# A change to a kernel

A Trainium2 kernel in Tile for eight cores. Each change is traced through the code before it is run; then its result is given, and at the end why.

## The inputs

From the reference program:

~~~python
kernel_name = 'mk_flamingo_gated_d2_seqx_r8_3512eb'
~~~

The reference program's inputs, by name, type and shape, before any split over the cores:

~~~text
x: bfloat16 [16, 128, 128]
ctx_1024: bfloat16 [16, 128, 128]
g_xattn: bfloat16 [2]
g_ffn: bfloat16 [2]
L0_xattn_w_q: bfloat16 [128, 128]
L0_xattn_b_q: bfloat16 [128]
L0_xattn_w_k: bfloat16 [128, 128]
L0_xattn_b_k: bfloat16 [128]
L0_xattn_w_v: bfloat16 [128, 128]
L0_xattn_b_v: bfloat16 [128]
L0_xattn_w_o: bfloat16 [128, 128]
L0_xattn_b_o: bfloat16 [128]
L0_ffn_gate_w: bfloat16 [128, 64]
L0_ffn_shared_gate_w: bfloat16 [128, 1]
L0_ffn_shared_gate_up_w: bfloat16 [128, 512]
L0_ffn_shared_down_w: bfloat16 [256, 128]
L0_ffn_expert_gate_up_w: bfloat16 [64, 128, 128]
L0_ffn_expert_down_w: bfloat16 [64, 64, 128]
L1_xattn_Wq: bfloat16 [128, 128]
L1_xattn_bq: bfloat16 [128]
L1_xattn_Wk: bfloat16 [128, 128]
L1_xattn_bk: bfloat16 [128]
L1_xattn_Wv: bfloat16 [128, 128]
L1_xattn_bv: bfloat16 [128]
L1_xattn_Wo: bfloat16 [128, 128]
L1_xattn_bo: bfloat16 [128]
L1_ffn_W: bfloat16 [128, 128]
L1_ffn_b: bfloat16 [128]
L1_ffn_V_r: bfloat16 [128, 32]
L1_ffn_C: bfloat16 [128, 32]
~~~

## The kernel

This version passes the check below.

~~~python
import numpy as np
import ml_dtypes
import concourse.bass as bass
import concourse.tile as tile
from concourse import mybir
BF = mybir.dt.bfloat16
F32 = mybir.dt.float32
U32 = mybir.dt.uint32
AF = mybir.ActivationFunctionType
ALU = mybir.AluOpType
AX = mybir.AxisListType
EPS = 1e-5
CS = float(1.0 / np.sqrt(8.0))
B3 = ("core_a", "core_b", "hbm")
def input_shard_spec():
    return {"x": (B3, None, None), "ctx_1024": (B3, None, None)}
def _consts():
    ident = np.eye(128, dtype=np.float32)
    upper = np.triu(np.ones((128, 128), np.float32))
    ones = np.ones((128, 128), np.float32)
    head = (np.arange(128)[:, None] // 16 == np.arange(8)[None, :]).astype(np.float32)
    return np.concatenate([ident, upper, ones, head], axis=1)
def kernel(tc, ins, outs):
    nc = tc.nc
    out = outs[0]
    mm = nc.tensor.matmul
    pools = []
    def pool(cm):
        pools.append(cm)
        return cm.__enter__()
    const = pool(tc.sbuf_pool(name="const", bufs=1))
    work = pool(tc.sbuf_pool(name="work", bufs=2))
    psum = pool(tc.psum_pool(name="psum", bufs=2))
    def ps(shape, dt, tag, name):
        return psum.tile(shape, dt, tag=tag, bufs={"s": 2, "t": 2, "m": 4}[tag], name=name)
    cf = _consts()
    consts_d = nc.inline_tensor(cf.astype(ml_dtypes.bfloat16), name="k_consts")
    rank_np = -(np.arange(8)[None, :] < np.arange(8)[:, None]).astype(np.float32)
    rank_d = nc.inline_tensor(rank_np, name="k_rank")
    def load(eng, name, shape, src):
        t = const.tile(shape, BF, name=name)
        eng.dma_start(out=t[:], in_=src)
        return t
    x = load(nc.sync, "x", [128, 2, 128], ins["x"].rearrange("b s d -> s b d"))
    cst = load(nc.scalar, "cst", [128, cf.shape[1]], consts_d[:])
    ctxt = load(nc.sync, "ctxt", [128, 2, 128], ins["ctx_1024"].rearrange("b s d -> s b d"))
    ident = cst[:, 0:128]
    upper_ones = cst[:, 128:384]
    headm = cst[:, 384:392]
    names = [dict(zip("qkvo", ("w_q", "w_k", "w_v", "w_o"))), dict(zip("qkvo", ("Wq", "Wk", "Wv", "Wo")))]
    bnames = [dict(zip("qkvo", ("b_q", "b_k", "b_v", "b_o"))), dict(zip("qkvo", ("bq", "bk", "bv", "bo")))]
    W = {}
    rows = {}
    brow = const.tile([1, 4, 128], BF, name="brow")
    def loadw(eng, n, l):
        W[n, l] = load(eng, f"w{n}{l}", [128, 128], ins[f"L{l}_xattn_{names[l][n]}"][:, :])
    def loadb(eng, n, l):
        src = ins[f"L{l}_xattn_{bnames[l][n]}"][:]
        if n in "qk":
            k = "qk".index(n) + 2 * l
            eng.dma_start(out=brow[:, k, :], in_=src.unsqueeze(0))
            rows[n, l] = brow[:, k, :]
        else:
            rows[n, l] = load(eng, f"b{n}{l}", [128, 128], src.partition_broadcast(128))
    loadw(nc.gpsimd, "k", 0)
    loadb(nc.gpsimd, "k", 0)
    loadw(nc.gpsimd, "q", 0)
    loadb(nc.gpsimd, "q", 0)
    gt = const.tile([128, 4], BF, name="gt")
    nc.sync.dma_start(out=gt[:, 0:2], in_=ins["g_xattn"][:].partition_broadcast(128))
    loadw(nc.sync, "v", 0)
    loadb(nc.sync, "v", 0)
    nc.sync.dma_start(out=gt[:, 2:4], in_=ins["g_ffn"][:].partition_broadcast(128))
    loadw(nc.sync, "o", 0)
    loadb(nc.sync, "o", 0)
    wg = const.tile([128, 65], BF, name="wg")
    nc.sync.dma_start(out=wg[:, 0:64], in_=ins["L0_ffn_gate_w"][:, :])
    nc.sync.dma_start(out=wg[:, 64:65], in_=ins["L0_ffn_shared_gate_w"][:, :])
    wgu = const.tile([128, 2, 64, 64], BF, name="wgu")
    def load_gu(c):
        for k2 in range(2):
            nc.sync.dma_start(
                out=wgu[:, k2, 16 * c : 16 * c + 16, :],
                in_=ins["L0_ffn_expert_gate_up_w"][16 * c : 16 * c + 16, :, 64 * k2 : 64 * k2 + 64].rearrange(
                    "e h f -> h e f"
                ),
            )
    for n in "kq":
        loadw(nc.sync, n, 1)
        loadb(nc.sync, n, 1)
    wsgu = load(nc.sync, "wsgu", [128, 512], ins["L0_ffn_shared_gate_up_w"][:, :])
    load_gu(0)
    load_gu(1)
    wsd = load(nc.sync, "wsd", [128, 2, 128], ins["L0_ffn_shared_down_w"].rearrange("(c p) h -> p c h", p=128))
    pid = nc.sync.partition_id()
    rmask = const.tile([64, 8], F32, name="rmask")
    nc.sync.dma_start(out=rmask[:], in_=rank_d[bass.ds(pid, 1), :].flatten().partition_broadcast(64))
    load_gu(2)
    for n in "vo":
        loadw(nc.sync, n, 1)
        loadb(nc.sync, n, 1)
    load_gu(3)
    wd = const.tile([128, 16, 2, 128], BF, name="wd")
    wdv = ins["L0_ffn_expert_down_w"].rearrange("(q e) (i r) h -> (e i) q (r h)", e=4, r=2)
    for c in range(2):
        nc.sync.dma_start(
            out=wd[:, 8 * c : 8 * c + 8].rearrange("p q r h -> p q (r h)"), in_=wdv[:, 8 * c : 8 * c + 8, :]
        )
    wf = load(nc.sync, "wf", [128, 128], ins["L1_ffn_W"][:, :])
    vr = load(nc.sync, "vr", [128, 32], ins["L1_ffn_V_r"][:, :])
    cr = load(nc.sync, "cr", [128, 32], ins["L1_ffn_C"][:, :])
    bf = load(nc.sync, "bf", [128, 128], ins["L1_ffn_b"][:].partition_broadcast(128))
    def ct(shape, dt, name):
        return const.tile(shape, dt, name=name)
    mhalf = ct([128, 2], F32, "mhalf")
    wpad = [ct([128, 2, 2, 8, 16], BF, f"wpad{l}") for l in range(2)]
    bpad = [ct([128, 2, 2, 8, 16], BF, f"bpad{l}") for l in range(2)]
    mpad = ct([128, 2, 2, 8, 16], BF, "mpad")
    v1 = [ct([128, 2, 16, 9], BF, f"v1_{l}") for l in range(2)]
    onesb = ct([128, 256], BF, "onesb")
    headm32 = ct([128, 8], F32, "headm32")
    identf = ct([128, 128], F32, "identf")
    wgf = ct([128, 65], F32, "wgf")
    tg = ct([128, 4], F32, "tg")
    tgbo = [ct([128, 128], F32, f"tgbo{l}") for l in range(2)]
    tgbf = ct([128, 128], F32, "tgbf")
    xp = ct([128, 2, 128], F32, "xp")
    x1 = ct([128, 2, 128], F32, "x1")
    x2 = ct([128, 2, 128], F32, "x2")
    x2p = ct([128, 2, 128], F32, "x2p")
    x3 = ct([128, 2, 128], F32, "x3")
    ctxT = ct([128, 256], BF, "ctxT")
    qT = [ct([128, 2, 2, 128], BF, f"qT{l}") for l in range(2)]
    kTm = [ct([128, 8, 2, 256], BF, f"kTm{l}") for l in range(2)]
    kTp = [ct([128, 2, 256], BF, f"kTp{l}") for l in range(2)]
    vec, act, pl_ = nc.vector, nc.scalar, nc.gpsimd
    flat = mpad[:].rearrange("p b g i d -> p (b g i d)")
    def zero(t):
        vec.memset(t[:].rearrange("p b g i d -> p (b g i d)").bitcast(U32), 0)
    def warm(n):
        for _ in range(n):
            pd = ps([128, 512], F32, "t", "pd")
            mm(pd[:], flat[:, 0:128], flat, start=True, stop=True)
    def stats(xt, mv, ve, name):
        st = work.tile([128, 6], F32, tag="st", bufs=4, name=f"st_{name}")
        vec.bn_stats(st[:], xt)
        vec.bn_aggr(mv, st[:])
        if ve is not None:
            vec.tensor_scalar(ve, mv[:, 1:2], EPS, None, ALU.add)
    def stat_tiles(name):
        return ct([128, 2, 2], F32, f"mv_{name}"), ct([128, 2], F32, f"ve_{name}"), ct([128, 2], F32, f"rs_{name}")
    def power(rs, ve, n):
        pl_.tensor_tensor(rs, ve, mhalf[:, 0:n], ALU.pow)
    def normed(xt, mv, rs, dt, name):
        xn = work.tile([128, 128], dt, tag=f"xn{'b' if dt == BF else 'f'}", bufs=4, name=f"xn_{name}")
        vec.tensor_scalar(xn[:], xt, mv[:, 0:1], rs, ALU.subtract, ALU.mult)
        return xn
    def tr(dst, src, tag="m", eng=None):
        pt = ps([src.shape[-1], 128], BF, tag, "pt")
        nc.tensor.transpose(pt[:], src, ident)
        if eng is vec:
            vec.tensor_copy(dst, pt[:])
        else:
            act.copy(dst, pt[:])
    def pad_row(l, n, eng):
        f = eng.copy if eng is act else eng.tensor_copy
        a = "qk".index(n)
        f(bpad[l][0:1, a, :, :, 0:8], rows[n, l].rearrange("p (g i d) -> p g i d", g=2, i=8))
    def pad_w(n):
        vec.tensor_copy(
            wpad[0][:, "qk".index(n), :, :, 0:8], W[n, 0][:].rearrange("p (g i d) -> p g i d", g=2, i=8)
        )
    def k_proj(l, g):
        pk = ps([128, 256], F32, "m", "pk")
        mm(pk[:], wpad[l][:, 1, g].rearrange("p i d -> p (i d)"), ctxT[:], start=True, stop=False)
        mm(pk[:], bpad[l][:, 1, g].rearrange("p i d -> p (i d)"), onesb[:], start=False, stop=True)
        return pk
    def v_proj(l, b):
        pv = ps([128, 16, 8], F32, "m", "pv")
        mm(pv[:], ctxT[:, 128 * b : 128 * b + 128], W["v", l][:], start=True, stop=True)
        vec.tensor_tensor(
            v1[l][:, b, :, 0:8], pv[:], rows["v", l][:].rearrange("p (h d) -> p h d", d=8), ALU.add
        )
    def q_proj(l, b, xn):
        xnT = work.tile([128, 128], BF, tag="xnT", bufs=2, name="xnT")
        tr(xnT[:], xn[:])
        for g in range(2):
            pq = ps([128, 128], F32, "m", "pq")
            mm(pq[:], wpad[l][:, 0, g].rearrange("p i d -> p (i d)"), xnT[:], start=True, stop=False)
            mm(pq[:], bpad[l][:, 0, g].rearrange("p i d -> p (i d)"), onesb[:, 0:128], start=False, stop=True)
            act.mul(qT[l][:, b, g, :], pq[:], CS)
    units = [(0, 0), (0, 1), (1, 0), (1, 1)]
    class Attn:
        def __init__(self, l, xres, xo):
            self.l, self.xres, self.xo = l, xres, xo
            self.po, self.qm, self.pT, self.sm = {}, {}, {}, {}
        def S(self, k):
            b, g = units[k // 2]
            hh = k % 2
            sm = ps([128, 4, 128], F32, "s", "sm")
            mm(
                sm[:],
                qT[self.l][:, b, g, :],
                kTm[self.l][:, 4 * hh : 4 * hh + 4, g, 128 * b : 128 * b + 128],
                start=True,
                stop=True,
            )
            self.sm[k] = sm
        def X(self, k):
            b, g = units[k // 2]
            hh = k % 2
            vec.tensor_reduce(mpad[:, b, g, 4 * hh : 4 * hh + 4, 8:9], self.sm[k][:], AX.X, ALU.max, negate=True)
        def M(self, u):
            b, g = units[u]
            pq = ps([128, 128], F32, "m", "pqm")
            mm(pq[:], ident, qT[self.l][:, b, g, :], start=True, stop=False)
            mm(pq[:], mpad[:, b, g].rearrange("p i d -> p (i d)"), ident, start=False, stop=True)
            self.qm[u] = work.tile([128, 128], BF, tag="qm", bufs=3, name="qm")
            act.copy(self.qm[u][:], pq[:])
        def T(self, k):
            b, g = units[k // 2]
            st = ps([128, 4, 128], F32, "t", "st")
            for i in range(4):
                mm(
                    st[:, i, :],
                    kTm[self.l][:, 4 * (k % 2) + i, g, 128 * b : 128 * b + 128],
                    self.qm[k // 2][:],
                    start=True,
                    stop=True,
                )
            self.pT[k] = work.tile([128, 4, 128], BF, tag="pT", bufs=3, name="pT")
            act.activation(self.pT[k][:], st[:], AF.Exp)
        def A(self, k):
            b, g = units[k // 2]
            if b not in self.po:
                self.po[b] = ps([128, 16, 9], F32, "m", f"po{b}")
            for i in range(4):
                h = 8 * g + 4 * (k % 2) + i
                mm(self.po[b][:, h, :], self.pT[k][:, i, :], v1[self.l][:, b, h, :], start=True, stop=True)
        def F(self, b):
            po = self.po[b]
            rc = work.tile([128, 16, 1], F32, tag="rc", name="rc")
            vec.reciprocal(rc[:], po[:, :, 8:9])
            self.on = work.tile([128, 16, 8], BF, tag="on", name="on")
            vec.tensor_tensor(self.on[:], po[:, :, 0:8], rc[:].to_broadcast([128, 16, 8]), ALU.mult)
        def G(self, b):
            oT = work.tile([128, 128], BF, tag="oT", name="oT")
            tr(oT[:], self.on[:].rearrange("p h d -> p (h d)"))
            self.pw = ps([128, 128], F32, "m", "pw")
            mm(self.pw[:], oT[:], W["o", self.l][:], start=True, stop=True)
        def R(self, b):
            l = self.l
            vec.scalar_tensor_tensor(self.xo[b], self.pw[:], tg[:, l : l + 1], self.xres[b], ALU.mult, ALU.add)
        def run(self, steps, extra=None):
            for step in steps.split():
                if step[0].islower():
                    extra[step]()
                else:
                    getattr(self, step[0])(int(step[1]))
    PIPE = "S0 S1 X0 X1 S2 M0 X2 S3 X3 S4 T0 T1 X4 S5 M1 A0 X5 S6 T2 A1 X6 S7 T3 M2 X7 A2 T4 A3 F0 T5 M3 A4 T6 G0 A5 T7 R0"
    E = mybir.EngineType
    order = tc.manual_schedule(engines={E.PE, E.DVE, E.Activation})
    order.__enter__()
    pl_.memset(mhalf[:], -0.5)
    pl_.memset(onesb[:], 1.0)
    pl_.memset(v1[0][:], 1.0)
    zero(mpad)
    zero(wpad[0])
    zero(bpad[0])
    vec.memset(bpad[0][0:1, 1, :, :, 8:9], 1.0)
    vec.tensor_copy(headm32[:], headm)
    warm(6)
    for b in range(2):
        tr(ctxT[:, 128 * b : 128 * b + 128], ctxt[:, b, :])
    mva, vea, rsa = stat_tiles("a0")
    for b in range(2):
        stats(x[:, b, :], mva[:, b], None, f"a0{b}")
    vec.tensor_scalar(vea[:], mva[:, :, 1], EPS, None, ALU.add)
    power(rsa[:], vea[:], 2)
    pad_w("k")
    pad_row(0, "k", act)
    pad_row(0, "q", act)
    warm(1)
    pk = [k_proj(0, g) for g in range(2)]
    act.copy(kTp[0][:, 0, :], pk[0][:])
    xn = [normed(x[:, b, :], mva[:, b], rsa[:, b : b + 1], BF, f"a0{b}") for b in range(2)]
    pad_w("q")
    warm(2)
    def mask0(i):
        vec.tensor_scalar(kTm[0][:, i, 0, :], kTp[0][:, 0, :], headm32[:, i : i + 1], None, ALU.mult)
    def mask0a(i):
        act.mul(kTm[0][:, i, 1, :], pk[1][:], headm32[:, i : i + 1])
    for i in range(4):
        mask0(i)
    q_proj(0, 0, xn[0])
    at0 = Attn(0, [xp[:, b, :] for b in range(2)], [x1[:, b, :] for b in range(2)])
    at0.S(0)
    for i in range(4, 8):
        mask0(i)
    at0.S(1)
    for i in range(4):
        mask0a(i)
    at0.X(0)
    warm(1)
    q_proj(0, 1, xn[1])
    for i in range(4, 8):
        mask0a(i)
    act.activation(tg[:], gt[:], AF.Tanh)
    at0.X(1)
    at0.S(2)
    v_proj(0, 0)
    v_proj(0, 1)
    pl_.tensor_scalar(tgbo[0][:], rows["o", 0][:], tg[:, 0:1], None, ALU.mult)
    pl_.tensor_tensor(xp[:], x[:], tgbo[0][:].unsqueeze(1).to_broadcast([128, 2, 128]), ALU.add)
    pl_.tensor_copy(identf[:], ident)
    pl_.tensor_copy(wgf[:], wg[:])
    at0.run(PIPE.split("S2 ")[1])
    cnts = ct([64, 8, 1], F32, "cnts")
    of = ct([128, 2, 128], BF, "of")
    every = ct([128, 2, 8, 128], BF, "every")
    hiT = ct([128, 256], BF, "hiT")
    xfT = ct([128, 256], F32, "xfT")
    mask = ct([128, 2, 64], BF, "mask")
    WT = ct([64, 256], BF, "WT")
    t8 = ct([128, 2, 8], F32, "t8")
    nm = ct([128, 2], F32, "nm")
    ex = ct([128, 2, 64], F32, "ex")
    mvf, vef, rsf = stat_tiles("f")
    xf = {}
    pf = {}
    pl = ps([128, 2, 65], F32, "m", "pl")
    def r_stat(b):
        stats(x1[:, b, :], mvf[:, b], vef[:, b : b + 1], f"f{b}")
        power(rsf[:, b : b + 1], vef[:, b : b + 1], 1)
    def r_norm(b):
        xf[b] = normed(x1[:, b, :], mvf[:, b], rsf[:, b : b + 1], F32, f"f{b}")
        pf[b] = ps([128, 128], F32, "s", "pxf")
        nc.tensor.transpose(pf[b][:], xf[b][:], identf[:])
        act.copy(xfT[:, 128 * b : 128 * b + 128], pf[b][:])
    def r_logit(b):
        mm(pl[:, b, :], xfT[:, 128 * b : 128 * b + 128], wgf[:], start=True, stop=True)
    def r_hi(b):
        vec.tensor_copy(hiT[:, 128 * b : 128 * b + 128], xfT[:, 128 * b : 128 * b + 128])
    def r_top(b):
        vec.max(t8[:, b, :], pl[:, b, 0:64])
        rep = work.tile([128, 64], F32, tag="rep", name="rep")
        vec.match_replace(rep[:], t8[:, b, :], pl[:, b, 0:64], -3.0e38)
        vec.tensor_tensor(mask[:, b, :], rep[:], pl[:, b, 0:64], ALU.not_equal)
        vec.tensor_scalar(nm[:, b : b + 1], t8[:, b, 0:1], -1.0, None, ALU.mult)
        act.activation(ex[:, b, :], pl[:, b, 0:64], AF.Exp, bias=nm[:, b : b + 1])
    def w1T(n):
        pt = ps([128, 128], BF, "t", "ptw")
        nc.tensor.transpose(pt[:], W[n, 1][:], ident)
        if n in "kq":
            act.copy(wpad[1][:, "qk".index(n), :, :, 0:8], pt[:].rearrange("p (g i d) -> p g i d", g=2, i=8))
        else:
            t = ct([128, 128], BF, f"wT{n}")
            act.copy(t[:], pt[:])
            W[n, 1] = t
    def mask1(i, eng):
        if eng is act:
            act.mul(kTm[1][:, i], kTp[1][:], headm32[:, i : i + 1])
        else:
            vec.tensor_scalar(kTm[1][:, i], kTp[1][:], headm32[:, i : i + 1], None, ALU.mult)
    pl_.memset(wpad[1][:], 0.0)
    pl_.memset(bpad[1][:], 0.0)
    pl_.memset(bpad[1][0:1, 1, :, :, 8:9], 1.0)
    pl_.memset(v1[1][:], 1.0)
    pad_row(1, "k", pl_)
    pad_row(1, "q", pl_)
    pl_.tensor_scalar(tgbo[1][:], rows["o", 1][:], tg[:, 1:2], None, ALU.mult)
    w1T("k")
    w1T("q")
    r_stat(0)
    at0.run("A6 A7 F1")
    r_norm(0)
    at0.G(1)
    for g in range(2):
        pk = k_proj(1, g)
        act.copy(kTp[1][:, g, :], pk[:])
    r_logit(0)
    at0.R(1)
    r_stat(1)
    r_hi(0)
    r_top(0)
    mask1(0, vec)
    mask1(1, act)
    r_norm(1)
    mask1(2, vec)
    r_logit(1)
    mask1(3, act)
    r_hi(1)
    mask1(4, vec)
    r_top(1)
    thz = ct([128, 2, 1], F32, "thz")
    act.activation(thz[:], pl[:, :, 64:65], AF.Tanh, scale=0.5)
    dumm = ct([128, 2], F32, "dumm")
    act.activation(dumm[:, 0:1], thz[:, 0, :], AF.Silu)
    mask1(5, vec)
    pp = ps([64, 256], F32, "s", "pp")
    mm(pp[:], mask[:, 0, :], upper_ones, start=True, stop=False)
    mm(pp[:, 128:256], mask[:, 1, :], upper_ones[:, 0:128], start=False, stop=True)
    mycnt = ct([64, 1], F32, "mycnt")
    posT = ct([64, 256], F32, "posT")
    em = ct([128, 2, 64], F32, "em")
    sm8 = ct([128, 2], F32, "sm8")
    rc8 = ct([128, 2], F32, "rc8")
    sg0 = ct([128, 2], F32, "sg0")
    sg = ct([128, 2], F32, "sg")
    pre = ct([64, 8], F32, "pre")
    thr0 = ct([64, 1], F32, "thr0")
    thr = ct([64, 1], F32, "thr")
    WL = ct([64, 256], BF, "WL")
    wbc = ct([128, 16, 256], BF, "wbc")
    wl_d = nc.dram_tensor("wl_scratch", [64, 256], BF)
    vec.tensor_copy(mycnt[:], pp[:, 255:256])
    with tc.collective(replica_groups=[list(range(8))], shared_outs=[cnts[:]], sems=1) as cc:
        (recv,) = cc.sems
        n = cc.remote_dma_broadcast_einops(cnts[:], mycnt[:], remote_sem=recv, repeat="R p f -> S p R f")
        cc.wait_inc(recv, n, acquire=[cnts[:]])
    hb = ct([128, 16, 2, 256], BF, "hb")
    hw = ct([128, 16, 2, 256], BF, "hw")
    gv = wgu[:].rearrange("p a (q e) (f r) -> p a q r (e f)", e=4, r=2)
    py = [ps([128, 128], F32, "m", f"py{b}") for b in range(2)]
    ash = ct([128, 2, 256], BF, "ash")
    xsh = ct([128, 2, 128], F32, "xsh")
    gu = {}
    def mm_gate(q):
        pg = ps([128, 2, 256], F32, "s", "pg")
        pu = ps([128, 2, 256], F32, "t", "pu")
        for r in range(2):
            w = wsgu[:, 128 * r : 128 * r + 128] if q < 0 else gv[:, 0, q, r]
            mm(pg[:, r, :], w, hiT[:], start=True, stop=True)
        for r in range(2):
            w = wsgu[:, 256 + 128 * r : 384 + 128 * r] if q < 0 else gv[:, 1, q, r]
            mm(pu[:, r, :], w, hiT[:], start=True, stop=True)
        gu[q] = [pg, pu]
    def silu(q):
        sl_ = work.tile([128, 2, 256], BF, tag="sil", bufs=3, name="sil")
        act.activation(sl_[:], gu[q][0][:], AF.Silu)
        if q % 2 == 1 and 0 < q < 14:
            us = work.tile([128, 2, 256], BF, tag="us", bufs=3, name="us")
            act.copy(us[:], gu[q][1][:])
            gu[q][1] = us
        gu[q][0] = sl_
    def prod(q):
        vec.tensor_tensor(ash[:] if q < 0 else hb[:, q], gu[q][0][:], gu[q][1][:], ALU.mult)
    def scale(q):
        e = pl_ if q % 3 == 1 else vec
        e.tensor_tensor(hw[:, q], hb[:, q], wbc[:, q, :].unsqueeze(1).to_broadcast([128, 2, 256]), ALU.mult)
    def down(q):
        for r in range(2):
            for b in range(2):
                mm(
                    py[b][:],
                    hw[:, q, r, 128 * b : 128 * b + 128],
                    wd[:, q, r, :],
                    start=(q == 0 and r == 0),
                    stop=(q == 15 and r == 1),
                )
    mm_gate(-1)
    mm_gate(0)
    silu(-1)
    silu(0)
    for b in range(2):
        vec.scalar_tensor_tensor(
            em[:, b], ex[:, b], 1.0, mask[:, b, :], ALU.mult, ALU.mult, accum_out=sm8[:, b : b + 1]
        )
    vec.reciprocal(rc8[:], sm8[:])
    for b in range(2):
        wtok = work.tile([128, 64], BF, tag="wtok", name="wtok")
        vec.tensor_scalar(wtok[:], em[:, b], rc8[:, b : b + 1], None, ALU.mult)
        tr(WT[:, 128 * b : 128 * b + 128], wtok[:])
    vec.tensor_copy(posT[:], pp[:])
    vec.tensor_scalar(sg0[:], thz[:, :, 0], 0.5, 0.5, ALU.mult, ALU.add)
    vec.tensor_scalar(sg[:], sg0[:], tg[:, 2:3], None, ALU.mult)
    prod(-1)
    vec.scalar_tensor_tensor(
        pre[:], cnts[:].rearrange("p r f -> p (r f)"), 1.0, rmask[:], ALU.mult, ALU.mult, accum_out=thr0[:]
    )
    vec.tensor_scalar(thr[:], thr0[:], 64.0, None, ALU.add)
    vec.scalar_tensor_tensor(WL[:], posT[:], thr[:, 0:1], WT[:], ALU.is_le, ALU.mult)
    nc.sync.dma_start(out=wl_d[:, :], in_=WL[:])
    for c in range(2):
        for e4 in range(4):
            src = wl_d[:, :].rearrange("(q e) t -> e q t", e=4)[e4][8 * c : 8 * c + 8]
            nc.sync.dma_start(
                out=wbc[32 * e4 : 32 * e4 + 32, 8 * c : 8 * c + 8, :], in_=src.partition_broadcast(32)
            )
    prod(0)
    psh = []
    def shared_down(b):
        psh.append(ps([128, 128], F32, "m", "psh"))
        for c in range(2):
            mm(psh[b][:], ash[:, c, 128 * b : 128 * b + 128], wsd[:, c, :], start=(c == 0), stop=(c == 1))
        vec.scalar_tensor_tensor(xsh[:, b, :], psh[b][:], sg[:, b : b + 1], x1[:, b, :], ALU.mult, ALU.add)
    vrT = ct([32, 128], BF, "vrT")
    crT = ct([32, 128], BF, "crT")
    weff = ct([128, 128], BF, "weff")
    def ffn_w():
        tr(vrT[:], vr[:])
        tr(crT[:], cr[:])
        pwf = ps([128, 128], F32, "m", "pwf")
        mm(pwf[:], wf[:], ident, start=True, stop=False)
        mm(pwf[:], vrT[:], crT[:], start=False, stop=True)
        act.copy(weff[:], pwf[:])
        pl_.tensor_scalar(tgbf[:], bf[:], tg[:, 3:4], None, ALU.mult)
    LAG = 10
    for q in range(1, 16):
        mm_gate(q)
        silu(q)
        prod(q)
        if q == 1:
            shared_down(0)
            shared_down(1)
        if q in (2, 3):
            mask1(4 + q, vec)
        if q == 4:
            w1T("v")
            w1T("o")
        if q in (5, 6):
            v_proj(1, q - 5)
        if q >= LAG:
            scale(q - LAG)
            down(q - LAG)
    act.activation(dumm[:, 1:2], gu[15][0][:, 0, 0:1], AF.Exp)
    ffn_w()
    for q in range(16 - LAG, 16):
        scale(q)
        down(q)
    for b in range(2):
        vec.scalar_tensor_tensor(x2[:, b, :], py[b][:], tg[:, 2:3], xsh[:, b, :], ALU.mult, ALU.add)
    mvb, veb, rsb = stat_tiles("a1")
    for b in range(2):
        stats(x2[:, b, :], mvb[:, b], None, f"a1{b}")
    vec.tensor_scalar(veb[:], mvb[:, :, 1], EPS, None, ALU.add)
    power(rsb[:], veb[:], 2)
    pl_.tensor_tensor(x2p[:], x2[:], tgbo[1][:].unsqueeze(1).to_broadcast([128, 2, 128]), ALU.add)
    xn = [normed(x2[:, b, :], mvb[:, b], rsb[:, b : b + 1], BF, f"a1{b}") for b in range(2)]
    q_proj(1, 0, xn[0])
    at1 = Attn(1, [x2p[:, b, :] for b in range(2)], [x3[:, b, :] for b in range(2)])
    at1.run("S0 S1")
    q_proj(1, 1, xn[1])
    at1.run(PIPE.split("S1 ")[1])
    mvg, veg, rsg = stat_tiles("g")
    x3p = {}
    with tc.collective(replica_groups=[list(range(8))], shared_outs=[every[:]], sems=2) as cc:
        def f_stat(b):
            stats(x3[:, b, :], mvg[:, b], veg[:, b : b + 1], f"g{b}")
            power(rsg[:, b : b + 1], veg[:, b : b + 1], 1)
            x3p[b] = work.tile([128, 128], F32, tag="x3p", name="x3p")
            pl_.tensor_tensor(x3p[b][:], x3[:, b, :], tgbf[:], ALU.add)
        def f_out(b):
            xn = normed(x3[:, b, :], mvg[:, b], rsg[:, b : b + 1], BF, f"g{b}")
            xnT = work.tile([128, 128], BF, tag="xnT", bufs=2, name="xnT")
            tr(xnT[:], xn[:])
            pf_ = ps([128, 128], F32, "m", "pf")
            mm(pf_[:], xnT[:], weff[:], start=True, stop=True)
            return pf_
        def f_send(b, pf_):
            vec.scalar_tensor_tensor(of[:, b, :], pf_[:], tg[:, 3:4], x3p[b][:], ALU.mult, ALU.add)
            n = cc.remote_dma_broadcast_einops(
                every[:, b], of[:, b, :], remote_sem=cc.sems[b], repeat="R p f -> S p R f"
            )
            cc.wait_inc(cc.sems[b], n, acquire=[every[:, b]])
            nc.sync.dma_start(out=out.rearrange("(r b) s d -> b s r d", r=8)[b], in_=every[:, b])
        f_stat(0)
        at1.run("A6 A7 F1")
        p0 = f_out(0)
        at1.run("G1")
        f_send(0, p0)
        at1.run("R1")
        f_stat(1)
        p1 = f_out(1)
        f_send(1, p1)
    order.__exit__(None, None, None)
    for cm in reversed(pools):
        cm.__exit__(None, None, None)
~~~

## The check

Each version is built for the chip and then run in the instruction-level simulator with its race detector on. The run must end, and the outputs must be finite and agree with the reference within bounds. A version can fail by a data race, a semaphore race, a deadlock, NaN or inf, wrong values, a read of memory that it has not written, or a refusal by the build. The simulator fills memory that was never written with NaN and refuses most reads of bytes that still belong to an earlier tile. Tile gives a tile its slot at its first write; tiles of one tag take their slots in the order in which the code first writes them, while other ready work may be reordered; a deadlock over slots is found when the kernel is built.

## Change 1, to the kernel above

~~~diff
--- before.py
+++ after.py
@@ -62,10 +62,10 @@
             rows[n, l] = brow[:, k, :]
         else:
             rows[n, l] = load(eng, f"b{n}{l}", [128, 128], src.partition_broadcast(128))
-    loadw(nc.gpsimd, "k", 0)
-    loadb(nc.gpsimd, "k", 0)
-    loadw(nc.gpsimd, "q", 0)
-    loadb(nc.gpsimd, "q", 0)
+    loadw(nc.scalar, "k", 0)
+    loadb(nc.sync, "k", 0)
+    loadw(nc.sync, "q", 0)
+    loadb(nc.sync, "q", 0)
     gt = const.tile([128, 4], BF, name="gt")
     nc.sync.dma_start(out=gt[:, 0:2], in_=ins["g_xattn"][:].partition_broadcast(128))
     loadw(nc.sync, "v", 0)
@@ -134,13 +134,13 @@
     kTm = [ct([128, 8, 2, 256], BF, f"kTm{l}") for l in range(2)]
     kTp = [ct([128, 2, 256], BF, f"kTp{l}") for l in range(2)]
     vec, act, pl_ = nc.vector, nc.scalar, nc.gpsimd
-    flat = mpad[:].rearrange("p b g i d -> p (b g i d)")
+    wz = ct([128, 512], BF, "wz")
     def zero(t):
         vec.memset(t[:].rearrange("p b g i d -> p (b g i d)").bitcast(U32), 0)
     def warm(n):
         for _ in range(n):
             pd = ps([128, 512], F32, "t", "pd")
-            mm(pd[:], flat[:, 0:128], flat, start=True, stop=True)
+            mm(pd[:], wz[:, 0:128], wz[:], start=True, stop=True)
     def stats(xt, mv, ve, name):
         st = work.tile([128, 6], F32, tag="st", bufs=4, name=f"st_{name}")
         vec.bn_stats(st[:], xt)
@@ -193,7 +193,7 @@
     class Attn:
         def __init__(self, l, xres, xo):
             self.l, self.xres, self.xo = l, xres, xo
-            self.po, self.qm, self.pT, self.sm = {}, {}, {}, {}
+            self.po, self.qm, self.pT, self.sm, self.st = {}, {}, {}, {}, {}
         def S(self, k):
             b, g = units[k // 2]
             hh = k % 2
@@ -215,8 +215,10 @@
             pq = ps([128, 128], F32, "m", "pqm")
             mm(pq[:], ident, qT[self.l][:, b, g, :], start=True, stop=False)
             mm(pq[:], mpad[:, b, g].rearrange("p i d -> p (i d)"), ident, start=False, stop=True)
+            self.pq = pq
+        def Q(self, u):
             self.qm[u] = work.tile([128, 128], BF, tag="qm", bufs=3, name="qm")
-            act.copy(self.qm[u][:], pq[:])
+            act.copy(self.qm[u][:], self.pq[:])
         def T(self, k):
             b, g = units[k // 2]
             st = ps([128, 4, 128], F32, "t", "st")
@@ -228,8 +230,10 @@
                     start=True,
                     stop=True,
                 )
+            self.st[k] = st
+        def E(self, k):
             self.pT[k] = work.tile([128, 4, 128], BF, tag="pT", bufs=3, name="pT")
-            act.activation(self.pT[k][:], st[:], AF.Exp)
+            act.activation(self.pT[k][:], self.st[k][:], AF.Exp)
         def A(self, k):
             b, g = units[k // 2]
             if b not in self.po:
@@ -257,64 +261,78 @@
                     extra[step]()
                 else:
                     getattr(self, step[0])(int(step[1]))
-    PIPE = "S0 S1 X0 X1 S2 M0 X2 S3 X3 S4 T0 T1 X4 S5 M1 A0 X5 S6 T2 A1 X6 S7 T3 M2 X7 A2 T4 A3 F0 T5 M3 A4 T6 G0 A5 T7 R0"
+    PIPE = (
+        "S2 X2 M0 Q0 S3 X3 S4 X4 T0 E0 T1 M1 Q1 E1 S5 X5 S6 X6 A0 T2 E2 M2 Q2 S7 X7 A1 T3 E3 A2 T4 E4 M3 Q3 A3 F0 "
+        "T5 E5 A4 T6 E6 G0 A5 T7 R0 E7"
+    )
     E = mybir.EngineType
-    order = tc.manual_schedule(engines={E.PE, E.DVE, E.Activation})
+    order = tc.manual_schedule(engines={E.PE, E.DVE, E.Activation, E.Pool})
     order.__enter__()
     pl_.memset(mhalf[:], -0.5)
     pl_.memset(onesb[:], 1.0)
     pl_.memset(v1[0][:], 1.0)
-    zero(mpad)
+    vec.memset(wz[:].bitcast(U32), 0)
     zero(wpad[0])
     zero(bpad[0])
     vec.memset(bpad[0][0:1, 1, :, :, 8:9], 1.0)
+    zero(mpad)
     vec.tensor_copy(headm32[:], headm)
     warm(6)
     for b in range(2):
         tr(ctxT[:, 128 * b : 128 * b + 128], ctxt[:, b, :])
     mva, vea, rsa = stat_tiles("a0")
-    for b in range(2):
-        stats(x[:, b, :], mva[:, b], None, f"a0{b}")
+    stats(x[:, 0, :], mva[:, 0], None, "a00")
+    stats(x[:, 1, :], mva[:, 1], None, "a01")
     vec.tensor_scalar(vea[:], mva[:, :, 1], EPS, None, ALU.add)
     power(rsa[:], vea[:], 2)
     pad_w("k")
     pad_row(0, "k", act)
-    pad_row(0, "q", act)
     warm(1)
     pk = [k_proj(0, g) for g in range(2)]
-    act.copy(kTp[0][:, 0, :], pk[0][:])
-    xn = [normed(x[:, b, :], mva[:, b], rsa[:, b : b + 1], BF, f"a0{b}") for b in range(2)]
+    pad_row(0, "q", act)
+    for g in range(2):
+        act.copy(kTp[0][:, g, :], pk[g][:])
     pad_w("q")
+    xn = {0: normed(x[:, 0, :], mva[:, 0], rsa[:, 0:1], BF, "a00")}
     warm(2)
-    def mask0(i):
-        vec.tensor_scalar(kTm[0][:, i, 0, :], kTp[0][:, 0, :], headm32[:, i : i + 1], None, ALU.mult)
-    def mask0a(i):
-        act.mul(kTm[0][:, i, 1, :], pk[1][:], headm32[:, i : i + 1])
+    def mask0(i, g, eng=None):
+        if eng is act:
+            act.mul(kTm[0][:, i, g, :], kTp[0][:, g, :], headm32[:, i : i + 1])
+        else:
+            vec.tensor_scalar(kTm[0][:, i, g, :], kTp[0][:, g, :], headm32[:, i : i + 1], None, ALU.mult)
     for i in range(4):
-        mask0(i)
+        mask0(i, 0)
     q_proj(0, 0, xn[0])
     at0 = Attn(0, [xp[:, b, :] for b in range(2)], [x1[:, b, :] for b in range(2)])
-    at0.S(0)
+    at0.run("S0")
     for i in range(4, 8):
-        mask0(i)
-    at0.S(1)
+        mask0(i, 0)
+    at0.run("S1 X0")
+    xn[1] = normed(x[:, 1, :], mva[:, 1], rsa[:, 1:2], BF, "a01")
     for i in range(4):
-        mask0a(i)
-    at0.X(0)
+        mask0(i, 1, act)
+    at0.run("X1")
     warm(1)
+    for i in range(4, 8):
+        mask0(i, 1)
+    at0.run(PIPE.split(" S4")[0])
     q_proj(0, 1, xn[1])
-    for i in range(4, 8):
-        mask0a(i)
     act.activation(tg[:], gt[:], AF.Tanh)
-    at0.X(1)
-    at0.S(2)
-    v_proj(0, 0)
-    v_proj(0, 1)
+    for b in range(2):
+        v_proj(0, b)
     pl_.tensor_scalar(tgbo[0][:], rows["o", 0][:], tg[:, 0:1], None, ALU.mult)
     pl_.tensor_tensor(xp[:], x[:], tgbo[0][:].unsqueeze(1).to_broadcast([128, 2, 128]), ALU.add)
     pl_.tensor_copy(identf[:], ident)
     pl_.tensor_copy(wgf[:], wg[:])
-    at0.run(PIPE.split("S2 ")[1])
+    pl_.memset(wpad[1][:], 0.0)
+    pl_.memset(bpad[1][:], 0.0)
+    pl_.memset(bpad[1][0:1, 1, :, :, 8:9], 1.0)
+    pl_.memset(v1[1][:], 1.0)
+    pl_.memset(kTm[1][:, 0:4], 0.0)
+    pl_.memset(kTm[1][:, 4:8], 0.0)
+    pad_row(1, "k", pl_)
+    pad_row(1, "q", pl_)
+    at0.run("S4" + PIPE.split(" S4")[1])
     cnts = ct([64, 8, 1], F32, "cnts")
     of = ct([128, 2, 128], BF, "of")
     every = ct([128, 2, 8, 128], BF, "every")
@@ -357,47 +375,35 @@
             t = ct([128, 128], BF, f"wT{n}")
             act.copy(t[:], pt[:])
             W[n, 1] = t
-    def mask1(i, eng):
-        if eng is act:
-            act.mul(kTm[1][:, i], kTp[1][:], headm32[:, i : i + 1])
-        else:
-            vec.tensor_scalar(kTm[1][:, i], kTp[1][:], headm32[:, i : i + 1], None, ALU.mult)
-    pl_.memset(wpad[1][:], 0.0)
-    pl_.memset(bpad[1][:], 0.0)
-    pl_.memset(bpad[1][0:1, 1, :, :, 8:9], 1.0)
-    pl_.memset(v1[1][:], 1.0)
-    pad_row(1, "k", pl_)
-    pad_row(1, "q", pl_)
-    pl_.tensor_scalar(tgbo[1][:], rows["o", 1][:], tg[:, 1:2], None, ALU.mult)
+    def mask1(i):
+        nc.sync.dma_start(out=kTm[1][16 * i : 16 * i + 16, i], in_=kTp[1][16 * i : 16 * i + 16])
     w1T("k")
     w1T("q")
     r_stat(0)
     at0.run("A6 A7 F1")
     r_norm(0)
     at0.G(1)
+    r_logit(0)
+    at0.R(1)
+    r_stat(1)
     for g in range(2):
         pk = k_proj(1, g)
         act.copy(kTp[1][:, g, :], pk[:])
-    r_logit(0)
-    at0.R(1)
-    r_stat(1)
+    for i in range(8):
+        mask1(i)
     r_hi(0)
     r_top(0)
-    mask1(0, vec)
-    mask1(1, act)
+    warm(3)
     r_norm(1)
-    mask1(2, vec)
     r_logit(1)
-    mask1(3, act)
     r_hi(1)
-    mask1(4, vec)
     r_top(1)
     thz = ct([128, 2, 1], F32, "thz")
     act.activation(thz[:], pl[:, :, 64:65], AF.Tanh, scale=0.5)
     dumm = ct([128, 2], F32, "dumm")
     act.activation(dumm[:, 0:1], thz[:, 0, :], AF.Silu)
-    mask1(5, vec)
-    pp = ps([64, 256], F32, "s", "pp")
+    pl_.tensor_scalar(tgbo[1][:], rows["o", 1][:], tg[:, 1:2], None, ALU.mult)
+    pp = ps([64, 256], F32, "m", "pp")
     mm(pp[:], mask[:, 0, :], upper_ones, start=True, stop=False)
     mm(pp[:, 128:256], mask[:, 1, :], upper_ones[:, 0:128], start=False, stop=True)
     mycnt = ct([64, 1], F32, "mycnt")
@@ -456,12 +462,8 @@
                     hw[:, q, r, 128 * b : 128 * b + 128],
                     wd[:, q, r, :],
                     start=(q == 0 and r == 0),
-                    stop=(q == 15 and r == 1),
+                    stop=(q == 10 and r == 1),
                 )
-    mm_gate(-1)
-    mm_gate(0)
-    silu(-1)
-    silu(0)
     for b in range(2):
         vec.scalar_tensor_tensor(
             em[:, b], ex[:, b], 1.0, mask[:, b, :], ALU.mult, ALU.mult, accum_out=sm8[:, b : b + 1]
@@ -470,7 +472,12 @@
     for b in range(2):
         wtok = work.tile([128, 64], BF, tag="wtok", name="wtok")
         vec.tensor_scalar(wtok[:], em[:, b], rc8[:, b : b + 1], None, ALU.mult)
-        tr(WT[:, 128 * b : 128 * b + 128], wtok[:])
+        tr(WT[:, 128 * b : 128 * b + 128], wtok[:], "m", vec)
+    mm_gate(-1)
+    mm_gate(0)
+    silu(-1)
+    silu(0)
+    mm_gate(1)
     vec.tensor_copy(posT[:], pp[:])
     vec.tensor_scalar(sg0[:], thz[:, :, 0], 0.5, 0.5, ALU.mult, ALU.add)
     vec.tensor_scalar(sg[:], sg0[:], tg[:, 2:3], None, ALU.mult)
@@ -484,7 +491,7 @@
     for c in range(2):
         for e4 in range(4):
             src = wl_d[:, :].rearrange("(q e) t -> e q t", e=4)[e4][8 * c : 8 * c + 8]
-            nc.sync.dma_start(
+            (nc.sync if e4 % 2 == 0 else nc.gpsimd).dma_start(
                 out=wbc[32 * e4 : 32 * e4 + 32, 8 * c : 8 * c + 8, :], in_=src.partition_broadcast(32)
             )
     prod(0)
@@ -505,29 +512,37 @@
         mm(pwf[:], vrT[:], crT[:], start=False, stop=True)
         act.copy(weff[:], pwf[:])
         pl_.tensor_scalar(tgbf[:], bf[:], tg[:, 3:4], None, ALU.mult)
-    LAG = 10
+    late = {10: [0], 11: [2, 1], 12: [3], 13: [4, 5], 14: [6], 15: [7, 8]}
     for q in range(1, 16):
-        mm_gate(q)
         silu(q)
+        if q < 15:
+            mm_gate(q + 1)
         prod(q)
         if q == 1:
             shared_down(0)
             shared_down(1)
-        if q in (2, 3):
-            mask1(4 + q, vec)
         if q == 4:
             w1T("v")
             w1T("o")
         if q in (5, 6):
             v_proj(1, q - 5)
-        if q >= LAG:
-            scale(q - LAG)
-            down(q - LAG)
+        if q == 12:
+            ffn_w()
+        if q in late:
+            for d in late[q]:
+                scale(d)
+            for d in late[q]:
+                if d % 3 != 1:
+                    down(d)
+            if q > 11:
+                down(3 * (q - 12) + 1)
     act.activation(dumm[:, 1:2], gu[15][0][:, 0, 0:1], AF.Exp)
-    ffn_w()
-    for q in range(16 - LAG, 16):
+    for q in (13, 9, 11, 12, 14, 15, 10):
         scale(q)
-        down(q)
+        if q % 3 != 1:
+            down(q)
+    down(13)
+    down(10)
     for b in range(2):
         vec.scalar_tensor_tensor(x2[:, b, :], py[b][:], tg[:, 2:3], xsh[:, b, :], ALU.mult, ALU.add)
     mvb, veb, rsb = stat_tiles("a1")
@@ -539,9 +554,10 @@
     xn = [normed(x2[:, b, :], mvb[:, b], rsb[:, b : b + 1], BF, f"a1{b}") for b in range(2)]
     q_proj(1, 0, xn[0])
     at1 = Attn(1, [x2p[:, b, :] for b in range(2)], [x3[:, b, :] for b in range(2)])
-    at1.run("S0 S1")
+    at1.run("S0 S1 X0 X1")
+    at1.run(PIPE.split(" M0")[0])
     q_proj(1, 1, xn[1])
-    at1.run(PIPE.split("S1 ")[1])
+    at1.run("M0" + PIPE.split(" M0")[1])
     mvg, veg, rsg = stat_tiles("g")
     x3p = {}
     with tc.collective(replica_groups=[list(range(8))], shared_outs=[every[:]], sems=2) as cc:
~~~

### Trace

1. The diff in order.
 - `loadw`/`loadb` for k0 and q0 move from the gpsimd queue to scalar and sync.
 - `wz` [128, 512] BF replaces `flat` (mpad) as the operand of `warm`.
 - `Attn` splits M into M/Q (`self.pq`) and T into T/E (`self.st`). `PIPE` is rewritten and no longer holds S0, S1, X0, X1.
 - Pool joins the manual schedule. `wz` is zeroed first and `mpad` later.
 - Layer 0 start: both kTp halves are copied, `mask0(i, g, eng)` is new, and S/X/q_proj are reordered.
 - Layer 1 memsets move earlier; `kTm[1]` is zeroed in two halves. `mask1` becomes a sync DMA of 16 partitions.
 - `warm(3)` is added, `pp` moves from tag "s" to "m", and `tgbo[1]` moves later.
 - `down` gets `stop=(q == 10 ...)`. `mm_gate(-1..1)` now follow the WT transposes, whose copies go to the Vector engine.
 - Half of the wbc DMAs go to gpsimd.
 - The expert loop gets a `late` table and split scale/down lists, replacing `LAG`. at1 is re-split.

2. Does `wz` have its bytes before `warm(6)`? `vec.memset(wz[:].bitcast(U32), 0)` covers all 512 columns and precedes it in the code. `mpad` is zeroed before X0 writes column 8 and before M0 reads all its columns. Both close.

3. Attention order. M0 needs X0 and X1; both run before the first part of `PIPE` in either layer. M1 (k 2, 3) follows X3, M2 follows X4 and X5, and M3 follows X7. Every M is followed at once by its Q, so the single `self.pq` is never overwritten early. T0 and T1 follow Q0, T2 follows Q1, T4 follows Q2, T6 follows Q3. A0 follows E0 and v_proj in layer 0, A5 follows E5, and A7 (run later) follows E7. The method `E` lives in the class, while the outer `E = mybir.EngineType` is another name; `getattr(self, "E")` finds the method.

4. Slots in attention. pT has 3: E3 needs A0, E4 needs A1, E5 needs A2, E6 needs A3, E7 needs A4, and each A stands earlier in the string. qm has 3: Q3 needs T0 and T1, both earlier. "s": S4 needs X2, S5 needs X3, S6 needs X4, S7 needs X5, all earlier. "t": T1 is written before E1 with T0 already consumed by E0, so two suffice. No cycle.

5. q_proj(0, 1) runs after "S3 X3" and before S4, whose unit is (1, 0) and reads `qT` of b=1. The `split(" S4")` pieces rejoin as "S4 X4 T0 ...". In layer 1 `split(" M0")` gives "S2 X2" and "M0 Q0 ...", with q_proj(1, 1) before S4. xn[1] is made before both uses. These orders hold.

6. `mask1`: `kTm[1][16 * i : 16 * i + 16, i]` is [16, 2, 256], as is the kTp slice. Partitions come from dim 0, and i = 0..7 covers head slot i's 16 rows; all other rows are zeros from the two Pool memsets. This matches `headm` (p // 16 == i). Tile orders the memset, the ACT copies and the DMA. Legal and equivalent.

7. "m" has 4 slots. Around the router: pw, pl, then two pk, then pp and the two WT transposes. pl dies after `thz`, pp after `posT`. During the experts, psh and pv come and go before `py` is first written at q=10; ffn_w at q=12 adds at most two beside the two `py`. No excess. The second `pp` matmul still lacks `start`, and no other group opens in its bank.

8. Does `mm_gate(1)` before `prod(-1)` deadlock on "t"? pu(1) needs pu(-1)'s slot, released by `prod(-1)` on the Vector engine. Vector work before it needs the WT transposes (before mm_gate(-1) on PE), pp, thz and silu(-1). None needs PE work after mm_gate(1). PE merely waits. In the loop mm_gate(q+1) needs pu(q-1), released by prod(q-1) or by the `us` copy, both earlier. At q=4 only pu(5) is live beside the `ptw` tile. Closes.

9. wbc DMAs on gpsimd are plain copies, which that queue may issue; they wait on WL's store through Tile's tracking of `wl_d`, as the sync ones do. The Pool order has no entry that waits on later Pool work here. Closes.

10. The expert loop: is every `hw[:, d]` scaled before its `down`? The only writer is `e.tensor_tensor(hw[:, q], ...)` in `scale`. By hand, from `late` and `down(3 * (q - 12) + 1)`:
 - q=10: scale 0; down 0 (start).
 - q=11: scale 2, 1; down 2 (1 % 3 == 1, so it is skipped).
 - q=12: scale 3; down 3; then 3*0+1 = 1: down 1, scaled at q=11. Good.
 - q=13: scale 4, 5; down 5; then 3*1+1 = 4: down 4, scaled in this trip. Good.
 - q=14: `late[14]` is [6]: scale 6; down 6; then 3*2+1 = 7: down 7. But 7 stands only in `late[15]`.
 - q=15: scale 7, 8; down 8; then 3*3+1 = 10: down 10. But scale(10) is the last of `(13, 9, 11, 12, 14, 15, 10)`, after the loop.
 - After: down 9, 11, 12, 14, 15, then 13, then 10 again.

11. Can anything else have filled `hw[:, 7]` before down(7)? `hw = ct([128, 16, 2, 256], BF, "hw")` is one const tile with its own name and `bufs=1`, no memset touches it, and no other line writes it. Tile orders accesses by the traced order, so scale(7), traced after down(7), is a write after a read and waits for it; it cannot be moved ahead. PE is manually scheduled, so down(7) stays in its place. Thus `hw[:, 7, r, 128 * b : 128 * b + 128]` is read as the stationary operand on bytes nobody wrote, on every schedule and every core.

12. Does this hang instead? PE's down(7) waits on no producer of hw[:, 7]; Pool's scale(7) (7 % 3 == 1) waits on PE, which waits on nothing from it. No cycle, so the read really takes place.

13. Consequences further on. hw[:, 10] is read the same way at q=15, and expert group 10 is then accumulated twice, so even finite leftovers would give wrong sums. The `stop` flag on q=10 is raised in the loop and more matmuls follow into `py`; the Trainium skill's PSUM page states that `last_mm` has no observable effect, so this alone is harmless on the chip. The unwritten bytes are NaN in the simulator, and the accumulation would carry them through `py` into x2 and the outputs.

14. Weighing. Slots, attention order, masks and the new DMA queues hold. The certain fault is down(7) at q=14, one trip before scale(7), followed by down(10) at q=15. It is met first as a read of never-written `hw` bytes; NaN in `py` and a doubled group 10 are its later effects. The forecast is failure by an unwritten read, with NaN as the nearest alternative name for it.

Verdict before the run: it reads memory that it has not written, or goes out of bounds (chance of passing: 3 in 100).

### Result

The version read memory that it had not written, or went out of bounds.

~~~text
concourse.bass_interp.WorkerFailure: Worker process crashed during simulation: 1 (exit code 1), 2 (exit code 1), 3 (exit code 1), 4 (exit code 1), 5 (exit code 1), 6 (exit code 1), 7 (exit code 1), 8 (exit code 1)
Worker 1 raised RuntimeError: Attempt to read data for sbuf tensor hw_585 (id: 123) accessed memory that's uninitialized
(The other workers' errors are in this exception's `raised`, and on stderr.)
~~~

## Trying a fix

Steps 10, 11 and 13 found this: tensor `hw_585` (id 123), uninitialized in Worker 1, is `hw`, read by `down(7)` before `scale(7)`. `down(3 * (q - 12) + 1)` runs one trip early; `down(10)` shares that slip and repeats. Starting one trip later cures both.

~~~diff
--- before.py
+++ after.py
@@ -535,6 +535,6 @@
                 if d % 3 != 1:
                     down(d)
-            if q > 11:
-                down(3 * (q - 12) + 1)
+            if q > 12:
+                down(3 * (q - 13) + 1)
     act.activation(dumm[:, 1:2], gu[15][0][:, 0, 0:1], AF.Exp)
     for q in (13, 9, 11, 12, 14, 15, 10):
~~~

Trips 13, 14 and 15 now call down 1, 4 and 7, scaled at trips 11, 13 and 15. Groups 0, 2, 3, 5, 6, 8 join them in the loop; 9, 11, 12, 14, 15, 13, 10 follow. That is 16 groups once each, 0 first and 10 last. No slot is added. The remaining risk is a fault in layer 1, whose dependent work lay behind the failed read; steps 3 to 5 hold there. Chance of passing: 90 in 100.

The patched version passed the check.

The run confirms that sixteen groups, each scaled before its single `down`, pass with the change's slots, queues and attention order; no chip ran the patched version. The patch cures the fault and keeps the table and the Pool/Vector split. It gives up only the earlier places of `down(1)` and `down(4)`, each now one trip later although both had their bytes in time.

## Why change 1 failed

The rule is that SBUF bytes must be written before a plain matmul such as `down` reads them, and in unrolled code like this a write to the same tile that comes later in traced order cannot supply them. The error text gives the first half; Tile's tracking of accesses gives the second. Before the change, `scale(q - LAG)` stood directly before `down(q - LAG)`. A chip would be harmed too: stale SBUF would enter `py` in place of group 7's products, and once more through the early `down(10)`, beside the true group 10 added at the end.

The trace in hindsight. Steps 10 and 11 decided it and hold: the first sets `late` against the index formula trip by trip, the second rules out another writer and a reordering. The doubled group 10 of step 13 is absent from the patched version, where `down(10)` runs once and last, matching `stop=(q == 10 and r == 1)`. The passing run also supports steps 4, 7, 8 and 9 on slots and queue order, since those lines are unchanged. NaN reaching the outputs was never seen, because the read was refused first.

To carry over. When a fixed producer/consumer lag is replaced by a hand-written table plus an index formula, list for every index the trip of its write and of its read, through the last trip, and count that each index is consumed exactly once.
